# A change to a kernel

A Trainium2 kernel in raw Bass. Each change is traced through the code before it is run; then its result is given, and at the end why.

## The inputs

From the reference program:

~~~python
kernel_name = 'mk_xattn_ffn_d1_seqx_r2_07dc6f'
~~~

The reference program's inputs, by name, type and shape:

~~~text
x: float32 [4, 2048, 512]
ctx_1024: float32 [4, 154, 512]
mask_SxS2_ik0: int32 [2048, 154]
L0_xattn_Wq: float32 [16, 512, 32]
L0_xattn_Wk: float32 [16, 512, 32]
L0_xattn_Wv: float32 [16, 512, 32]
L0_xattn_Wo: float32 [512, 512]
L0_ffn_W1: float32 [512, 2048]
L0_ffn_b1: float32 [2048]
L0_ffn_A1: float32 [3, 512, 8]
L0_ffn_B1: float32 [3, 8, 2048]
L0_ffn_R1: float32 [512, 3]
L0_ffn_W2: float32 [2048, 512]
L0_ffn_b2: float32 [512]
L0_ffn_A2: float32 [3, 2048, 8]
L0_ffn_B2: float32 [3, 8, 512]
L0_ffn_R2: float32 [2048, 3]
~~~

## The kernel

This version passes the check below. Parts that the changes do not touch are left out, as marked.

~~~python
from contextlib import ExitStack
import concourse.bass as bass
from concourse import mybir
F32 = mybir.dt.float32
F32R = mybir.dt.float32r
I32 = mybir.dt.int32
ALU = mybir.AluOpType
ACT = mybir.ActivationFunctionType
AX = mybir.AxisListType
P = 128
B, S, D = 4, 2048, 512
KEYS, H = 154, 16
DK = D // H
F = 2048
E, R = 3, 8
EPS = 1e-5
C = D // P
G = C
HG = P // DK
LEFT = KEYS - P
TILE = 512
SUB = TILE // P
TILES = B * S // TILE
TILES_B = S // TILE
UNITS = G * SUB
PAIR = 2 * KEYS
ER = E * R
FC = F // P
MASKED = -3.0e38
Q = 32
AR = ER + E + 1
ARW = 2 * Q + 2
STACK = 3 * Q
LORA_LOADS = 2 * (E + 1) + 3 * 2 + 2 * 2
HI, LO = 0, 1
PARTS = ((HI, HI), (HI, LO), (LO, HI))
def raw(ap):
    return ap.bitcast(F32)
def held(engine, value):
    return value if isinstance(value, int) else engine.to_reg(value)
class Banks:
    def __init__(self, nc, stack):
        self.bank = [stack.enter_context(nc.psum_tensor(f"bank{i}", [P, 512], F32)) for i in range(8)]
    def __getitem__(self, i):
        return self.bank[i]
def prepare(nc, sem, banks, ident, sum_parts, wq, wo, ar, b2s, ctx, Wq, Wk, Wv, Wo, lora, k_parts, v_parts, b1_parts):
    A1, B1, R1, b1, A2, B2, R2, b2 = lora
    with ExitStack() as stack:
        def sb(name, shape, dt):
            return stack.enter_context(nc.sbuf_tensor(name, shape, dt))
# ... lines 51 to 82 left out
        USES = V0 + B + 1
# ... lines 84 to 101 left out
        WEIGHT_BEFORE = {C + 1: (0, 1), K0: (2,)}
        with nc.Block() as block:
            @block.sync
            def _(sp):
                sp.dma_start(ctx_main[:, :, :], ctx[:, 0:P, :].rearrange("b k d -> k b d")).then_inc(ctx_loaded, 16)
                for b in range(B):
                    sp.dma_start(ctx_left[b * LEFT:(b + 1) * LEFT, :], ctx[b, P:KEYS, :]).then_inc(ctx_loaded, 16)
                for w, t, s in ((Wk, wk_raw, wk_loaded), (Wq, wq_raw, wq_loaded)):
                    for c in range(C):
                        sp.dma_start(t[:, c, :].rearrange("p (h k) -> p h k", h=H),
                                     w[:, c * P:(c + 1) * P, :].rearrange("h p k -> p h k")).then_inc(s, 16)
                sp.wait_ge(lora_zero, 2)
                for c0, n, A, Rt in ((0, C, A1, R1), (C, FC, A2, R2)):
                    for e in range(E):
                        sp.dma_start(ar_raw[:, c0:c0 + n, e * R:(e + 1) * R],
                                     A[e, :, :].rearrange("(c p) r -> p c r", p=P)).then_inc(lora_loaded, 16)
                    sp.dma_start(ar_raw[:, c0:c0 + n, ER:ER + E],
                                 Rt.rearrange("(c p) e -> p c e", p=P)).then_inc(lora_loaded, 16)
                for q in range(3):
                    for cols, Bt in ((slice(0, F), B1), (slice(F, F + D), B2)):
                        sp.dma_start(b_raw[q * Q:q * Q + ER, cols],
                                     Bt.rearrange("e r h -> (e r) h")).then_inc(lora_loaded, 16)
                for q in range(2):
                    for cols, bt in ((slice(0, F), b1), (slice(F, F + D), b2)):
                        sp.dma_start(b_raw[q * Q + ER:q * Q + ER + 1, cols],
                                     bt.rearrange("(a h) -> a h", a=1)).then_inc(lora_loaded, 16)
                sp.wait_ge(bank_lo, V0)
                for i in (HI, LO):
                    for b in range(B):
                        sp.dma_start(k_parts[i, b, :, :, :], raw(k_out[:, i, :, b, :])).then_inc(parts_stored, 16)
                sp.wait_ge(bank_lo, USES)
                for i in (HI, LO):
                    sp.dma_start(v_parts[i, :, 0:P, :].rearrange("b k d -> k b d"),
                                 raw(v_out[:, :, i, :])).then_inc(parts_stored, 16)
                    for b in range(B):
                        sp.dma_start(v_parts[i, b, P:KEYS, :],
                                     raw(vl_out[b * LEFT:(b + 1) * LEFT, i, :])).then_inc(parts_stored, 16)
                sp.wait_ge(lora_lo, 2)
                sp.dma_start(b1_parts, raw(b1s[:, :])).then_inc(parts_stored, 16)
                sp.wait_ge(parts_stored, 16 * (2 * B + 2 + 2 * B + 1))
# ... lines 142 to 188 left out
            def _(act):
                for c in range(C):
                    act.dma_start(wv_raw[:, c, :].rearrange("p (h k) -> p h k", h=H),
                                  Wv[:, c * P:(c + 1) * P, :].rearrange("h p k -> p h k")).then_inc(wv_loaded, 16)
                act.dma_start(wo_raw[:, :, :], Wo.rearrange("(c p) d -> p c d", p=P)).then_inc(wo_loaded, 16)
                for u in range(USES):
                    for n in WEIGHT_BEFORE.get(u, ()):
                        src, dst, loaded = weights[n]
                        act.wait_ge(loaded, 16 * C)
                        nc.scalar.activation(dst[:, HI, :, :], src[:, :, :], ACT.Copy).then_inc(weight_hi, 1)
                    psum, parts = result(u)
                    act.wait_ge(bank_full, u + 1)
                    nc.scalar.activation(parts[HI], psum, ACT.Copy).then_inc(bank_hi, 1)
                act.wait_ge(lora_loaded, 16 * LORA_LOADS)
                act.wait_ge(lora_zero, 3)
                nc.scalar.activation(ar[:, :, 0:AR], ar_raw[:, :, :], ACT.Copy).then_inc(lora_hi, 1)
                nc.scalar.activation(b1s[:, :], b_raw[:, 0:F], ACT.Copy).then_inc(lora_hi, 1)
                nc.scalar.activation(b2s[:, :], b_raw[:, F:F + D], ACT.Copy).then_inc(lora_hi, 1)
            @block.vector
            def _(dve):
                for u in range(USES):
                    for n in WEIGHT_BEFORE.get(u, ()):
                        src, dst, loaded = weights[n]
                        dve.wait_ge(weight_hi, n + 1)
                        nc.vector.tensor_tensor(dst[:, LO, :, :], src[:, :, :], raw(dst[:, HI, :, :]),
                                                ALU.subtract).then_inc(weight_lo, 1)
                    psum, parts = result(u)
                    dve.wait_ge(bank_hi, u + 1)
                    nc.vector.tensor_tensor(parts[LO], psum, raw(parts[HI]), ALU.subtract).then_inc(bank_lo, 1)
                dve.wait_ge(lora_hi, 3)
                nc.vector.tensor_tensor(ar[:, :, Q:Q + AR], ar_raw[:, :, :], raw(ar[:, :, 0:AR]),
                                        ALU.subtract).then_inc(lora_lo, 1)
                for t, cols in ((b1s, slice(0, F)), (b2s, slice(F, F + D))):
                    nc.vector.tensor_tensor(t[Q:2 * Q, :], b_raw[Q:2 * Q, cols], raw(t[Q:2 * Q, :]),
                                            ALU.subtract).then_inc(lora_lo, 1)
            @block.gpsimd
            def _(pool):
                nc.gpsimd.memset(ident[:, :], 0.0).then_inc(ident_zero, 1)
                nc.gpsimd.memset(sum_parts[:, :], 0.0).then_inc(ident_zero, 1)
                pool.wait_ge(ident_zero, 2)
                nc.gpsimd.affine_select(out=ident[:, :], in_=ident[:, :], compare_op=ALU.not_equal, fill=1.0,
                                        base=0, pattern=[[-1, P]], channel_multiplier=1).then_inc(ident_ready, 1)
                nc.gpsimd.memset(ar_raw[:, :, :], 0.0).then_inc(lora_zero, 1)
                nc.gpsimd.memset(b_raw[:, :], 0.0).then_inc(lora_zero, 1)
                nc.gpsimd.memset(raw(ar[:, :, :]), 0.0).then_inc(lora_zero, 1)
                nc.gpsimd.affine_select(out=sum_parts[:, :], in_=sum_parts[:, :], compare_op=ALU.not_equal,
                                        fill=1.0, base=0, pattern=[[-1, AR]], channel_multiplier=1).then_inc(ident_zero, 1)
                pool.wait_ge(ident_zero, 3)
                nc.gpsimd.affine_select(out=sum_parts[:, :], in_=sum_parts[:, :], compare_op=ALU.not_equal,
                                        fill=1.0, base=-Q, pattern=[[-1, AR]], channel_multiplier=1).then_inc(ident_zero, 1)
                pool.wait_ge(bank_lo, C + 1)
                for i in (HI, LO):
                    for c in range(C):
                        last = nc.gpsimd.tensor_copy(
                            ctxT[:, i, c, :, P:KEYS],
                            raw(ctxT_left[:, i, c, :]).rearrange("p (b k) -> p b k", b=B))
                last.then_inc(left_copied, 1)
STEADY = {
    0: [("PV", -1, 2)],
    2: [("Q", 0, 1)],
    3: [("Q", 0, 2)],
    4: [("PV", -1, 3)],
    5: [("Y", -1, 0)],
    6: [("Y", -1, 1)],
    7: [("Y", -1, 2)],
    8: [("Y", -1, 3), ("PV", 0, 0)],
    9: [("Q", 0, 3)],
    10: [("A", 1, 0), ("A", 1, 1)],
    11: [("A", 1, 2), ("A", 1, 3)],
    12: [("PV", 0, 1)],
    13: [("Q", 1, 0)],
}
LAG = 3
STEPS = UNITS
BEFORE = {0: [("A", 0, c) for c in range(C)] + [("Q", 0, 0)]}
AFTER = {0: [("PV", 0, 2)], LAG - 1: [("PV", 0, 3)] + [("Y", 0, s) for s in range(SUB)]}
PLANS = {
# ... lines 266 to 272 left out
    turns, used = {}, []
    for kind in ("before", "first", "steady", "last", "after"):
# ... lines 275 to 279 left out
        if kind in ("first", "steady"):
            used = [(a, dt - 1, i) for a, dt, i in used]
            assert len(used) % 2 == 1
    return turns
def attention(nc, sem, banks, ident, wq, wo, x, mask, k_parts, v_parts, x1):
    with ExitStack() as stack:
        def sb(name, shape, dt):
            return stack.enter_context(nc.sbuf_tensor(name, shape, dt))
        keys = sb("keys", [P, 2, G, HG * KEYS], F32R)
        vals = sb("vals", [P, 2, G, HG, P], F32R)
        vals_left = sb("vals_left", [HG * LEFT, 2, G, P], F32R)
        xn = sb("xn", [P, SUB, D], F32)
        xres = sb("xres", [P, SUB, D], F32)
        xnT = sb("xnT", [P, 2, C, TILE], F32R)
        qT = sb("qT", [P, 2, 2, TILE], F32R)
# ... lines 295 to 303 left out
        oT = sb("oT", [P, 2, G, TILE], F32R)
# ... lines 305 to 313 left out
        score_bank = (banks[0], banks[1])
# ... lines 315 to 317 left out
        two_banks = (banks[6], banks[7])
# ... lines 319 to 321 left out
        keys_loaded, vals_loaded = sem("keys_loaded"), sem("vals_loaded")
# ... lines 323 to 336 left out
        full = {k: sem(f"{k}_full") for k in ("A", "Q", "Y", "PV")}
        hi = {k: sem(f"{k}_hi") for k in ("A", "Q", "PV")}
        lo = {k: sem(f"{k}_lo") for k in ("A", "Q", "PV")}
        y_added = sem("y_added")
        def count(t, i):
            return t * 4 + (i + 1)
        def units(t, n):
            return t * UNITS + (n + 1)
        turns = two_bank_plan()
        x_rows = x.rearrange("b (t s p) d -> (b t) p s d", s=SUB, p=P)
        x1_rows = x1.rearrange("(t s p) d -> t p s d", s=SUB, p=P)
        mask_rows = mask.rearrange("(t s p) k -> t p s k", s=SUB, p=P)
        def walk(kind, t, step):
            plan = PLANS[kind]
            steps = range(STEPS) if kind in ("first", "steady", "last") else range(LAG if kind == "after" else 1)
            for n in steps:
                if kind == "before":
                    late = None
                elif kind == "after":
                    late = (t, UNITS - LAG + n)
                elif n >= LAG:
                    late = (t, n - LAG)
                else:
                    late = None if kind == "first" else (t - 1, UNITS - LAG + n)
                step(n, late, [(a, t + dt, i, (a, dt, i)) for a, dt, i in plan.get(n, ())])
        def all_tiles(engine, tile):
            tile("before", 0)
            tile("first", 0)
            with engine.Fori(1, TILES - 1) as t:
                tile("steady", t)
            tile("last", TILES - 1)
            tile("after", TILES - 1)
        with nc.Block() as block:
            @block.sync
            def _(sp):
                def load_keys(b):
                    for i in (HI, LO):
                        for h in range(HG):
                            rows = slice(h * DK, (h + 1) * DK)
                            sp.dma_start(raw(keys[rows, i, :, h * KEYS:(h + 1) * KEYS]),
                                         k_parts[i, b, rows, :, :]).then_inc(keys_loaded, 16)
                def load_vals(b):
                    for i in (HI, LO):
                        for h in range(HG):
                            cols = slice(h * DK, (h + 1) * DK)
                            v = v_parts[i, b, :, :].rearrange("k (g c) -> k g c", g=G)
                            sp.dma_start(raw(vals[:, i, :, h, cols]), v[0:P, :, cols]).then_inc(vals_loaded, 16)
                            sp.dma_start(raw(vals_left[h * LEFT:(h + 1) * LEFT, i, :, cols]),
                                         v[P:KEYS, :, cols]).then_inc(vals_loaded, 16)
                def traffic(t, tb, ahead=True, new_batch=None):
                    sp.dma_start(xres[:, :, :], x_rows[t]).then_inc(xres_loaded, 16)
                    if ahead:
                        value = held(sp, count(t + 1, C - 1))
                        sp.wait_ge(ready, 3)
                        sp.wait_ge(full["A"], value)
                        sp.dma_start(xn[:, :, :], x_rows[t + 2]).then_inc(x_loaded, 16)
                    if new_batch is not None:
                        value = held(sp, units(t, UNITS - 1))
                        sp.wait_ge(ready, 3)
                        sp.wait_ge(scores_full, value)
                        load_keys(new_batch)
                    if ahead:
                        value = held(sp, t + 2)
                        sp.wait_ge(ready, 3)
                        sp.wait_ge(bias_done, value)
                        sp.dma_start(mask_in[:, :, :], mask_rows[(tb + 2) % TILES_B]).then_inc(mask_loaded, 16)
                    if new_batch is not None:
                        value = held(sp, count(t, G - 1))
                        sp.wait_ge(ready, 3)
                        sp.wait_ge(full["PV"], value)
                        load_vals(new_batch)
                    for s in range(SUB):
                        value = held(sp, count(t, s))
                        sp.wait_ge(ready, 3)
                        sp.wait_ge(y_added, value)
                        sp.dma_start(x1_rows[t, :, s, :], xres[:, s, :]).then_inc(x1_stored, 16)
                    value = held(sp, (t + 1) * 16 * SUB)
                    sp.wait_ge(ready, 3)
                    sp.wait_ge(x1_stored, value)
                sp.dma_start(xn[:, :, :], x_rows[0]).then_inc(x_loaded, 16)
                sp.dma_start(mask_in[:, :, :], mask_rows[0]).then_inc(mask_loaded, 16)
                sp.wait_ge(ready, 3)
                load_keys(0)
                load_vals(0)
                sp.wait_ge(full["A"], count(0, C - 1))
                sp.dma_start(xn[:, :, :], x_rows[1]).then_inc(x_loaded, 16)
                sp.wait_ge(bias_done, 1)
                sp.dma_start(mask_in[:, :, :], mask_rows[1]).then_inc(mask_loaded, 16)
                with sp.Fori(0, B - 1) as b:
                    for tb in range(TILES_B):
                        traffic(b * TILES_B + tb, tb, new_batch=b + 1 if tb == TILES_B - 1 else None)
                for tb in range(TILES_B):
                    traffic((B - 1) * TILES_B + tb, tb, ahead=tb < TILES_B - 2)
            @block.tensor
            def _(pe):
                def score(t, n):
                    g, s = n // SUB, n % SUB
                    if s == 0:
                        pe.wait_ge(lo["Q"], count(t, g))
                    if n == 0:
                        pe.wait_ge(keys_loaded, (t // TILES_B + 1) * (16 * 2 * HG))
                    if not (isinstance(t, int) and t == 0 and n == 0):
                        pe.wait_ge(scores_read, units(t, n - 1))
                    for m, (i, j) in enumerate(PARTS):
                        for p in range(2):
                            last = pe.matmul(score_bank[p][:, 0:PAIR], qT[:, g % 2, i, s * P:(s + 1) * P],
                                             keys[:, j, g, p * PAIR:(p + 1) * PAIR],
                                             start=(m == 0), stop=(m == 2))
                    last.then_inc(scores_full, 1)
                def transpose_probs(t, n):
                    g, s = n // SUB, n % SUB
                    early = isinstance(t, int) and t == 0
                    pe.wait_ge(probs_normed, units(t, n))
                    if not (early and n < 2):
                        pe.wait_ge(p_lo, units(t, n - 2))
                    if s == 0 and not (early and g == 0):
                        pe.wait_ge(left_lo, count(t, g - 1))
                    for h in range(HG):
                        pe.transpose(p_bank[n % 2][:, h * P:(h + 1) * P],
                                     normed[:, n % 4, h * P:(h + 1) * P], ident[:, :])
                    pe.transpose(left_bank[0:HG * LEFT, s * P:(s + 1) * P],
                                 normed[:, n % 4, HG * P:HG * KEYS], ident[:, :]).then_inc(p_full, 1)
                def stage(kind, what, t, i, rel):
                    if what == "PV":
                        pe.wait_ge(p_lo, units(t, SUB * i + SUB - 1))
                        pe.wait_ge(left_lo, count(t, i))
                        if i == 0:
                            pe.wait_ge(vals_loaded, (t // TILES_B + 1) * (16 * 4 * HG))
                        if not (isinstance(t, int) and t == 0 and i == 0):
                            pe.wait_ge(lo["PV"], count(t, i - 1))
                        m = 0
                        for h in range(HG + 1):
                            for a, b in PARTS:
# ... lines 470 to 472 left out
                                m += 1
                        last.then_inc(full["PV"], 1)
                        return
                    turn, before = turns[kind, rel]
                    bank = two_banks[turn]
                    if before is not None:
                        then = t - rel[1] + before[1]
                        pe.wait_ge(y_added if before[0] == "Y" else lo[before[0]], count(then, before[2]))
                    if what == "A":
                        if i == 0:
# ... lines 483 to 485 left out
                    elif what == "Q":
                        if i == 0:
                            pe.wait_ge(lo["A"], count(t, C - 1))
                        for m, (c, (a, b)) in enumerate((c, ab) for c in range(C) for ab in PARTS):
                            last = pe.matmul(bank[:, :], wq[:, a, c, i * P:(i + 1) * P], xnT[:, b, c, :],
                                             start=(m == 0), stop=(m == 3 * C - 1))
                    else:
                        if i == 0:
                            pe.wait_ge(lo["PV"], count(t, G - 1))
                        for m, (c, (a, b)) in enumerate((c, ab) for c in range(C) for ab in PARTS):
                            last = pe.matmul(bank[:, :], oT[:, a, c, i * P:(i + 1) * P], wo[:, b, c, :],
                                             start=(m == 0), stop=(m == 3 * C - 1))
                    last.then_inc(full[what], 1)
                def tile(kind, t):
                    def step(n, late, stages):
                        if kind in ("first", "steady", "last"):
                            score(t, n)
                        if late is not None:
                            transpose_probs(*late)
                        for s in stages:
                            stage(kind, *s)
                    walk(kind, t, step)
                all_tiles(pe, tile)
            @block.scalar
            def _(act):
                def split(psum, part, wait, value, done):
                    act.wait_ge(wait, value)
                    nc.scalar.activation(part, psum, ACT.Copy).then_inc(done, 1)
                def exps(t, n):
                    act.wait_ge(neg_done, units(t, n))
                    if not (isinstance(t, int) and t == 0 and n < 2):
                        act.wait_ge(probs_normed, units(t, n - 2))
                    for h in range(HG):
                        last = nc.scalar.activation(probs[:, n % 2, h, :], scores[:, n % 2, h, :], ACT.Exp,
                                                    bias=neg_top[:, n % 2, h:h + 1],
                                                    accum_out=total[:, n % 2, h:h + 1])
                    last.then_inc(exp_done, 1)
                def probs_hi(t, n):
                    g, s = n // SUB, n % SUB
                    if s == 0 and not (isinstance(t, int) and t == 0 and g < 2):
                        act.wait_ge(full["PV"], count(t, g - 2))
                    split(p_bank[n % 2][:, :].rearrange("p (h k) -> p h k", h=HG),
                          pT[:, g % 2, HI, :, s * P:(s + 1) * P], p_full, units(t, n), p_hi)
                    if s == SUB - 1:
                        split(left_bank[0:HG * LEFT, :], pT_left[:, g % 2, HI, :], p_full, units(t, n), left_hi)
                def tile(kind, t):
                    def step(n, late, stages):
                        if late is not None:
                            probs_hi(*late)
                        if kind in ("first", "steady", "last"):
                            exps(t, n)
                        for what, tt, i, rel in stages:
                            if what == "PV":
                                split(pv_bank[:, :], oT[:, HI, i, :], full[what], count(tt, i), hi[what])
                            elif what == "A":
                                split(two_banks[turns[kind, rel][0]][:, :], xnT[:, HI, i, :],
                                      full[what], count(tt, i), hi[what])
                            elif what == "Q":
                                split(two_banks[turns[kind, rel][0]][:, :], qT[:, i % 2, HI, :],
                                      full[what], count(tt, i), hi[what])
                    walk(kind, t, step)
                all_tiles(act, tile)
            @block.vector
            def _(dve):
                zeros = nc.vector.memset(raw(keys[:, :, :, :]), 0.0)
                zeros.then_inc(ready, 1)
                nc.vector.memset(minus_half[:, :], -0.5).then_inc(ready, 1)
                def split(psum, parts, wait, value, done):
                    dve.wait_ge(wait, value)
                    nc.vector.tensor_tensor(parts[LO], psum, raw(parts[HI]), ALU.subtract).then_inc(done, 1)
                def mask_bias(t):
                    dve.wait_ge(mask_loaded, (t + 1) * 16)
# ... lines 558 to 569 left out
                def read_scores(t, n):
# ... lines 571 to 586 left out
                    nc.vector.tensor_scalar(neg_top[:, n % 2, :], top[:, n % 2, :], -1.0,
                                            nan_row[:, n % SUB:n % SUB + 1], ALU.mult, ALU.add).then_inc(neg_done, 1)
                def invert(t, n):
                    dve.wait_ge(exp_done, units(t, n))
                    nc.vector.reciprocal(inv_total[:, n % 2, :], total[:, n % 2, :]).then_inc(inv_done, 1)
                def probs_lo(t, n):
                    g, s = n // SUB, n % SUB
                    split(p_bank[n % 2][:, :].rearrange("p (h k) -> p h k", h=HG),
                          [pT[:, g % 2, i, :, s * P:(s + 1) * P] for i in (HI, LO)], p_hi, units(t, n), p_lo)
                    if s == SUB - 1:
                        split(left_bank[0:HG * LEFT, :], [pT_left[:, g % 2, i, :] for i in (HI, LO)],
                              left_hi, count(t, g), left_lo)
                def row_stats(t, s):
                    if s == 0:
                        dve.wait_ge(x_loaded, (t + 1) * 16)
                    nc.vector.bn_stats(stats[:, s, :], xn[:, s, :]).then_inc(stats_step, 1)
                    first_step = held(dve, t * (2 * SUB) + (2 * s + 1))
                    dve.wait_ge(ready, 3)
                    dve.wait_ge(stats_step, first_step)
                    nc.vector.bn_aggr(moments[:, s, :], stats[:, s, :]).then_inc(stats_step, 1)
                    if s == SUB - 1:
                        dve.wait_ge(stats_step, (t + 1) * (2 * SUB))
                        nc.vector.tensor_scalar(var_eps[:, :], moments[:, :, 1], EPS, None,
                                                ALU.add).then_inc(var_done, 1)
                def tile(kind, t):
                    def step(n, late, stages):
                        if kind in ("first", "steady", "last"):
                            if n == 0:
                                mask_bias(t)
                            read_scores(t, n)
                            if n > 0:
                                invert(t, n - 1)
                        elif kind == "before":
                            for s in range(SUB):
                                row_stats(0, s)
                        if late is not None:
                            probs_lo(*late)
                        if kind in ("first", "steady") and 4 <= n < 4 + SUB:
                            row_stats(t + 1, n - 4)
                        for what, tt, i, rel in stages:
                            if what == "Y":
                                if i == 0:
                                    dve.wait_ge(xres_loaded, (tt + 1) * 16)
                                dve.wait_ge(full[what], count(tt, i))
                                nc.vector.tensor_tensor(xres[:, i, :], two_banks[turns[kind, rel][0]][:, :],
                                                        xres[:, i, :], ALU.add).then_inc(y_added, 1)
                            elif what == "PV":
                                split(pv_bank[:, :], [oT[:, j, i, :] for j in (HI, LO)],
                                      hi[what], count(tt, i), lo[what])
                            elif what == "A":
                                split(two_banks[turns[kind, rel][0]][:, :], [xnT[:, j, i, :] for j in (HI, LO)],
                                      hi[what], count(tt, i), lo[what])
                            else:
                                split(two_banks[turns[kind, rel][0]][:, :], [qT[:, i % 2, j, :] for j in (HI, LO)],
                                      hi[what], count(tt, i), lo[what])
                        if kind in ("first", "steady", "last") and n == UNITS - 1:
                            invert(t, n)
                    walk(kind, t, step)
                all_tiles(dve, tile)
            @block.gpsimd
            def _(pool):
                nc.gpsimd.memset(raw(vals[:, :, :, :, :]), 0.0)
                nc.gpsimd.memset(raw(vals_left[:, :, :, :]), 0.0).then_inc(ready, 1)
                def layer_norm(t):
                    pool.wait_ge(var_done, t + 1)
                    nc.gpsimd.tensor_tensor(rstd[:, :], var_eps[:, :], minus_half[:, :], ALU.pow).then_inc(rstd_done, 1)
                    tile_rstd = held(pool, t + 1)
                    pool.wait_ge(ready, 3)
                    pool.wait_ge(rstd_done, tile_rstd)
                    for s in range(SUB):
                        last = nc.gpsimd.tensor_scalar(xn[:, s, :], xn[:, s, :], moments[:, s, 0:1],
                                                       rstd[:, s:s + 1], ALU.subtract, ALU.mult)
                    last.then_inc(x_normed, 1)
                def normalise(t, n):
                    pool.wait_ge(inv_done, units(t, n))
                    if not (isinstance(t, int) and t == 0 and n < 4):
                        pool.wait_ge(p_full, units(t, n - 4))
                    inv = inv_total[:, n % 2, :].unsqueeze(2)
                    for a, b, c in ((0, P, 0), (P, KEYS, HG * P)):
                        last = nc.gpsimd.tensor_tensor(
                            normed[:, n % 4, c:c + HG * (b - a)].rearrange("p (h k) -> p h k", h=HG),
                            probs[:, n % 2, :, a:b], inv.to_broadcast([P, HG, b - a]), ALU.mult)
                    last.then_inc(probs_normed, 1)
                def tile(kind, t):
                    if kind == "before":
                        layer_norm(0)
                    if kind not in ("first", "steady", "last"):
                        return
                    for n in range(UNITS):
                        normalise(t, n)
                        if kind != "last" and n == 7:
                            layer_norm(t + 1)
                all_tiles(pool, tile)
def ffn(nc, sem, banks, ident, sum_parts, ar, b2s, W1, W2, b1_parts, x1, out):
    with ExitStack() as stack:
        def sb(name, shape, dt):
            return stack.enter_context(nc.sbuf_tensor(name, shape, dt))
# ... lines 684 to 725 left out
        GATE_STEPS = 9
        def blocks(t, j):
            return t * FC + (j + 1)
        def subs(t, s):
            return t * SUB + (s + 1)
# ... lines 731 to 733 left out
            return t * 2 + (2 if kind == "last" else 3)
        def first_nth(t):
            return 1 if isinstance(t, int) and t == 0 else t * 2
        w1_rows = W1.rearrange("(c p) f -> p c f", p=P)
        x1_rows = x1.rearrange("(t s p) d -> t p s d", s=SUB, p=P)
        out_rows = out.rearrange("b (t s p) d -> (b t) p s d", s=SUB, p=P)
        STATS = {0: 0, 2: 1, 4: 2, 6: 3}
        TURN = {1: 0, 3: 1, 5: 2, 7: 3}
        Z1, TURN_Z1, TURN_ZS1 = 9, 10, 14
        def all_tiles(engine, before, tile):
            before()
            tile("first", 0, 0)
            with engine.Fori(0, (TILES - 2) // 2) as pair:
                tile("steady", pair * 2 + 1, 1)
                tile("steady", pair * 2 + 2, 0)
            tile("last", TILES - 1, 1)
        with nc.Block() as block:
            @block.sync
            def _(sp):
                def load_x(t, s):
                    if not (isinstance(t, int) and t == 0 and s < 2):
                        value = held(sp, subs(t, s - 2))
                        sp.wait_ge(ready, 3)
                        sp.wait_ge(x_full, value)
                    sp.dma_start(xin[:, s % 2, :], x1_rows[t, :, s, :]).then_inc(xin_loaded[s % 2], 16)
                def tile(kind, t, parity):
                    if kind != "first":
                        for s in range(SUB):
                            value = held(sp, subs(t - 1, s))
                            sp.wait_ge(ready, 3)
                            sp.wait_ge(y_added, value)
                            sp.dma_start(out_rows[t - 1, :, s, :], xres[:, s, :]).then_inc(stored, 16)
                        value = held(sp, t * (16 * SUB))
                        sp.wait_ge(ready, 3)
                        sp.wait_ge(stored, value)
                    sp.dma_start(xres[:, :, :], x1_rows[t]).then_inc(xres_loaded, 16)
                    if kind == "steady":
                        for s in range(SUB):
                            load_x(t + 1, s)
                NEXT_X = {3: 0, 4: 1, 6: 2, 8: 3}
                def before():
                    load_x(0, 0)
                    load_x(0, 1)
                    for j in range(FC):
                        if j == 2:
                            load_x(0, 2)
                            load_x(0, 3)
                        if j in NEXT_X:
                            load_x(1, NEXT_X[j])
                        if j >= 2:
                            sp.wait_ge(w_lo, 2 * (j - 2) + 1)
                        sp.dma_start(xres[:, j % 2, :].rearrange("p (c f) -> p c f", c=C),
                                     w1_rows[:, :, j * P:(j + 1) * P]).then_inc(w_loaded[j % 2], 16)
                        if j >= 2:
                            sp.wait_ge(w_lo, 2 * (j - 2) + 2)
                        sp.dma_start(xres[:, 2 + j % 2, :], W2[j * P:(j + 1) * P, :]).then_inc(w_loaded[2 + j % 2], 16)
                        if j == 0:
                            sp.dma_start(raw(b1s[:, :]), b1_parts).then_inc(b1s_loaded, 16)
                    sp.wait_ge(w_lo, 2 * FC)
                all_tiles(sp, before, tile)
                for s in range(SUB):
                    sp.wait_ge(y_added, subs(TILES - 1, s))
                    sp.dma_start(out_rows[TILES - 1, :, s, :], xres[:, s, :]).then_inc(stored, 16)
                sp.wait_ge(stored, TILES * 16 * SUB)
# ... lines 798 to 868 left out
                def before():
                    for s in range(SUB):
                        turn_x(0, s)
                    z1(0, 0)
                    turn_z(0, 1)
                    turn_zs(0, 1)
                    f1(0, 0, 0)
                    f1(0, 1, 0)
                def tile(kind, t, parity):
                    more = kind != "last"
                    for j in range(FC):
                        f2(t, j)
                        if j + 2 < FC:
                            f1(t, j + 2, parity)
                        if more:
                            if j in TURN:
                                turn_x(t + 1, TURN[j])
                            elif j == Z1:
                                z1(t + 1, 1 - parity)
                            elif j == TURN_Z1:
                                turn_z(0, nth(kind, 0, t + 1))
                            elif j == TURN_ZS1:
                                turn_zs(0, nth(kind, 0, t + 1))
                    n = nth(kind, 1, t)
                    if more:
                        f1(t + 1, 0, 1 - parity, slice(0, 4))
                    turn_z(1, n)
                    if more:
                        f1(t + 1, 0, 1 - parity, slice(4, 3 * C + 1))
                        f1(t + 1, 1, 1 - parity, slice(0, 9))
                    turn_zs(1, n)
                    if more:
                        f1(t + 1, 1, 1 - parity, slice(9, 3 * C + 1))
                    lora2(n)
# ... lines 903 to 919 left out
                def exps(n):
                    act.wait_ge(gate_step, n * GATE_STEPS - (GATE_STEPS - 3))
                    nc.scalar.activation(g_exp[:, :, :], g_exp[:, :, :], ACT.Exp).then_inc(gate_exp, 1)
# ... lines 923 to 928 left out
                def before():
                    split_w(0)
                    for s in range(SUB):
                        x_part(0, s, 0)
                    copy_z(0, 1)
                    exps(1)
                    split_w(1)
                    copy_zs(0, 1)
                    relu(0, 0)
                    relu(0, 1)
                def tile(kind, t, parity):
                    more = kind != "last"
                    for j in range(FC):
                        if kind == "first" and j + 2 < FC:
                            split_w(j + 2)
                        if j + 2 < FC:
                            relu(t, j + 2)
                        if more:
                            if j in TURN:
                                x_part(t + 1, TURN[j], 1 - parity)
                            elif j == Z1:
                                copy_z(0, nth(kind, 0, t + 1))
                            elif j == TURN_Z1:
                                exps(nth(kind, 0, t + 1))
                            elif j == TURN_ZS1:
                                copy_zs(0, nth(kind, 0, t + 1))
                    n = nth(kind, 1, t)
                    copy_z(1, n)
                    exps(n)
                    if more:
                        relu(t + 1, 0)
                    copy_zs(1, n)
                    if more:
                        relu(t + 1, 1)
# ... lines 963 to 977 left out
                def row_stats(t, s):
                    v = t * (3 * SUB) + 3 * s
                    dve.wait_ge(xin_loaded[s % 2], t * (8 * SUB) + 16 * (s // 2 + 1))
                    nc.vector.bn_stats(stats[:, s % 2, :], xin[:, s % 2, :]).then_inc(stats_step, 1)
                    first_step = held(dve, v + 1)
                    dve.wait_ge(ready, 3)
                    dve.wait_ge(stats_step, first_step)
                    nc.vector.bn_aggr(moments[:, s % 2, :], stats[:, s % 2, :]).then_inc(stats_step, 1)
                    dve.wait_ge(stats_step, v + 2)
                    nc.vector.tensor_scalar(var_eps[:, s % 2:s % 2 + 1], moments[:, s % 2, 1:2], EPS, None,
                                            ALU.add).then_inc(stats_step, 1)
# ... lines 989 to 1001 left out
                    def after(k):
                        dve.wait_ge(gate_step, done + k)
# ... lines 1004 to 1031 left out
                def before():
                    row_stats(0, 0)
                    row_stats(0, 1)
                    split_w(0)
                    for s in range(SUB):
                        x_part(0, s, 0)
                        if s + 2 < SUB:
                            row_stats(0, s + 2)
                    route(0, 1)
                    split_w(1)
                    relu(0, 0)
                    relu(0, 1)
                def tile(kind, t, parity):
                    more = kind != "last"
                    for j in range(FC):
                        if kind == "first" and j + 2 < FC:
                            split_w(j + 2)
                        if more and j in STATS:
                            row_stats(t + 1, STATS[j])
                        if j + 2 < FC:
                            relu(t, j + 2)
                        if more:
                            if j in TURN:
                                x_part(t + 1, TURN[j], 1 - parity)
                            elif j == TURN_Z1:
                                route(0, nth(kind, 0, t + 1))
                    n = nth(kind, 1, t)
                    route(1, n)
                    if more:
                        relu(t + 1, 0)
                        relu(t + 1, 1)
                    dve.wait_ge(xres_loaded, (t + 1) * 16)
                    for s in range(SUB):
                        dve.wait_ge(y_full, subs(t, s))
                        nc.vector.tensor_tensor(xres[:, s, :], y_bank[s][:, :], xres[:, s, :],
                                                ALU.add).then_inc(y_added, 1)
                all_tiles(dve, before, tile)
            @block.gpsimd
            def _(pool):
                def layer_norm(t, s):
                    pool.wait_ge(stats_step, t * (3 * SUB) + (3 * s + 3))
                    nc.gpsimd.tensor_tensor(rstd[:, s % 2:s % 2 + 1], var_eps[:, s % 2:s % 2 + 1],
                                            minus_half[:, :], ALU.pow).then_inc(rstd_done, 1)
                    own_rstd = held(pool, subs(t, s))
                    pool.wait_ge(ready, 3)
                    pool.wait_ge(rstd_done, own_rstd)
                    nc.gpsimd.tensor_scalar(xin[:, s % 2, :], xin[:, s % 2, :], moments[:, s % 2, 0:1],
                                            rstd[:, s % 2:s % 2 + 1], ALU.subtract, ALU.mult).then_inc(x_normed, 1)
                for s in range(SUB):
                    layer_norm(0, s)
                with pool.Fori(1, TILES) as t:
                    for s in range(SUB):
                        layer_norm(t, s)
def build(nc, x, ctx, mask, Wq, Wk, Wv, Wo, W1, b1, A1, B1, R1, W2, b2, A2, B2, R2, out):
    k_parts = nc.dram_tensor("k_parts", (2, B, P, G, KEYS), F32, kind="Internal").ap()
    v_parts = nc.dram_tensor("v_parts", (2, B, KEYS, D), F32, kind="Internal").ap()
    b1_parts = nc.dram_tensor("b1_parts", (STACK, F), F32, kind="Internal").ap()
    x1 = nc.dram_tensor("x1", (B * S, D), F32, kind="Internal").ap()
    with ExitStack() as stack:
        def sem(name):
            return stack.enter_context(nc.semaphore(name))
        banks = Banks(nc, stack)
        ident = stack.enter_context(nc.sbuf_tensor("ident", [P, P], F32))
        sum_parts = stack.enter_context(nc.sbuf_tensor("sum_parts", [2 * Q, AR], F32))
        ar = stack.enter_context(nc.sbuf_tensor("ar", [P, C + FC, ARW], F32R))
        b2s = stack.enter_context(nc.sbuf_tensor("b2s", [STACK, D], F32R))
        with ExitStack() as first_two:
            wq = first_two.enter_context(nc.sbuf_tensor("wq", [P, 2, C, D], F32R))
            wo = first_two.enter_context(nc.sbuf_tensor("wo", [P, 2, C, D], F32R))
# ... lines 1101 to 1104 left out
_INS = ["x", "ctx_1024", "mask_SxS2_ik0", "L0_xattn_Wq", "L0_xattn_Wk", "L0_xattn_Wv", "L0_xattn_Wo",
        "L0_ffn_W1", "L0_ffn_b1", "L0_ffn_A1", "L0_ffn_B1", "L0_ffn_R1",
        "L0_ffn_W2", "L0_ffn_b2", "L0_ffn_A2", "L0_ffn_B2", "L0_ffn_R2"]
def kernel(**inputs):
# ... lines 1109 to 1114 left out
    for name in _INS:
        a = _np.ascontiguousarray(inputs[name])
        arrays[f"in_{name}_dram"] = a
        args.append(nc.dram_tensor(f"in_{name}_dram", a.shape, _mybir.dt.from_np(a.dtype), kind="ExternalInput").ap())
    args.append(nc.dram_tensor("out_0_dram", (B, S, D), F32, kind="ExternalOutput").ap())
# ... lines 1120 to 1123 left out
~~~

## The check

Each version is built for the chip and then run in the instruction-level simulator with its race detector on. The run must end, and the outputs must be finite and agree with the reference within bounds. A version can fail by a data race, a semaphore race, a deadlock, NaN or inf, wrong values, a read of memory that it has not written, or a refusal by the build. The simulator fills memory that was never written with NaN and refuses most reads of bytes that still belong to an earlier tile.

## Change 1, to the kernel above

~~~diff
--- before.py
+++ after.py
@@ -17,6 +17,7 @@
 C = D // P
 G = C
 HG = P // DK
+HALF = P // 2
 LEFT = KEYS - P
 TILE = 512
 SUB = TILE // P
@@ -245,18 +246,19 @@
                 last.then_inc(left_copied, 1)
 STEADY = {
     0: [("PV", -1, 2)],
-    2: [("Q", 0, 1)],
-    3: [("Q", 0, 2)],
-    4: [("PV", -1, 3)],
+    1: [("Q", 0, 1)],
+    3: [("PV", -1, 3)],
+    4: [("Q", 0, 2)],
     5: [("Y", -1, 0)],
     6: [("Y", -1, 1)],
-    7: [("Y", -1, 2)],
-    8: [("Y", -1, 3), ("PV", 0, 0)],
+    7: [("PV", 0, 0)],
+    8: [("Y", -1, 2)],
     9: [("Q", 0, 3)],
-    10: [("A", 1, 0), ("A", 1, 1)],
-    11: [("A", 1, 2), ("A", 1, 3)],
-    12: [("PV", 0, 1)],
-    13: [("Q", 1, 0)],
+    10: [("Y", -1, 3)],
+    11: [("A", 1, 0), ("A", 1, 1)],
+    12: [("A", 1, 2), ("A", 1, 3)],
+    13: [("PV", 0, 1)],
+    14: [("Q", 1, 0)],
 }
 LAG = 3
 STEPS = UNITS
@@ -285,7 +287,7 @@
     with ExitStack() as stack:
         def sb(name, shape, dt):
             return stack.enter_context(nc.sbuf_tensor(name, shape, dt))
-        keys = sb("keys", [P, 2, G, HG * KEYS], F32R)
+        keys = sb("keys", [P, 2, G, 2, PAIR], F32R)
         vals = sb("vals", [P, 2, G, HG, P], F32R)
         vals_left = sb("vals_left", [HG * LEFT, 2, G, P], F32R)
         xn = sb("xn", [P, SUB, D], F32)
@@ -346,10 +348,11 @@
         x_rows = x.rearrange("b (t s p) d -> (b t) p s d", s=SUB, p=P)
         x1_rows = x1.rearrange("(t s p) d -> t p s d", s=SUB, p=P)
         mask_rows = mask.rearrange("(t s p) k -> t p s k", s=SUB, p=P)
-        def walk(kind, t, step):
+        def walk(kind, t, step, engine_is_pe=False):
             plan = PLANS[kind]
             steps = range(STEPS) if kind in ("first", "steady", "last") else range(LAG if kind == "after" else 1)
             for n in steps:
+                found = plan.get(n, ()) if kind in ("before", "after") or engine_is_pe else plan.get(n - 1, ())
                 if kind == "before":
                     late = None
                 elif kind == "after":
@@ -358,7 +361,7 @@
                     late = (t, n - LAG)
                 else:
                     late = None if kind == "first" else (t - 1, UNITS - LAG + n)
-                step(n, late, [(a, t + dt, i, (a, dt, i)) for a, dt, i in plan.get(n, ())])
+                step(n, late, [(a, t + dt, i, (a, dt, i)) for a, dt, i in found])
         def all_tiles(engine, tile):
             tile("before", 0)
             tile("first", 0)
@@ -371,10 +374,11 @@
             def _(sp):
                 def load_keys(b):
                     for i in (HI, LO):
-                        for h in range(HG):
-                            rows = slice(h * DK, (h + 1) * DK)
-                            sp.dma_start(raw(keys[rows, i, :, h * KEYS:(h + 1) * KEYS]),
-                                         k_parts[i, b, rows, :, :]).then_inc(keys_loaded, 16)
+                        for p in range(2):
+                            for r in range(HG):
+                                h = 2 * p + r % 2
+                                sp.dma_start(raw(keys[r * DK:(r + 1) * DK, i, :, p, (r % 2) * KEYS:(r % 2 + 1) * KEYS]),
+                                             k_parts[i, b, h * DK:(h + 1) * DK, :, :]).then_inc(keys_loaded, 16)
                 def load_vals(b):
                     for i in (HI, LO):
                         for h in range(HG):
@@ -434,14 +438,13 @@
                     if s == 0:
                         pe.wait_ge(lo["Q"], count(t, g))
                     if n == 0:
-                        pe.wait_ge(keys_loaded, (t // TILES_B + 1) * (16 * 2 * HG))
+                        pe.wait_ge(keys_loaded, (t // TILES_B + 1) * (16 * 4 * HG))
                     if not (isinstance(t, int) and t == 0 and n == 0):
                         pe.wait_ge(scores_read, units(t, n - 1))
-                    for m, (i, j) in enumerate(PARTS):
-                        for p in range(2):
-                            last = pe.matmul(score_bank[p][:, 0:PAIR], qT[:, g % 2, i, s * P:(s + 1) * P],
-                                             keys[:, j, g, p * PAIR:(p + 1) * PAIR],
-                                             start=(m == 0), stop=(m == 2))
+                    for p in range(2):
+                        for j in (HI, LO):
+                            last = pe.matmul(score_bank[p][:, 0:PAIR], qT[:, g % 2, p, s * P:(s + 1) * P],
+                                             keys[:, j, g, p, :], start=(j == HI), stop=(j == LO))
                     last.then_inc(scores_full, 1)
                 def transpose_probs(t, n):
                     g, s = n // SUB, n % SUB
@@ -504,7 +507,7 @@
                             transpose_probs(*late)
                         for s in stages:
                             stage(kind, *s)
-                    walk(kind, t, step)
+                    walk(kind, t, step, engine_is_pe=True)
                 all_tiles(pe, tile)
             @block.scalar
             def _(act):
@@ -530,10 +533,6 @@
                         split(left_bank[0:HG * LEFT, :], pT_left[:, g % 2, HI, :], p_full, units(t, n), left_hi)
                 def tile(kind, t):
                     def step(n, late, stages):
-                        if late is not None:
-                            probs_hi(*late)
-                        if kind in ("first", "steady", "last"):
-                            exps(t, n)
                         for what, tt, i, rel in stages:
                             if what == "PV":
                                 split(pv_bank[:, :], oT[:, HI, i, :], full[what], count(tt, i), hi[what])
@@ -541,13 +540,20 @@
                                 split(two_banks[turns[kind, rel][0]][:, :], xnT[:, HI, i, :],
                                       full[what], count(tt, i), hi[what])
                             elif what == "Q":
-                                split(two_banks[turns[kind, rel][0]][:, :], qT[:, i % 2, HI, :],
-                                      full[what], count(tt, i), hi[what])
+                                bank = two_banks[turns[kind, rel][0]]
+                                act.wait_ge(full[what], count(tt, i))
+                                nc.scalar.activation(qT[0:HALF, i % 2, 0, :], bank[0:HALF, :], ACT.Copy)
+                                nc.scalar.activation(qT[HALF:P, i % 2, 1, :], bank[HALF:P, :],
+                                                     ACT.Copy).then_inc(hi[what], 1)
+                        if late is not None:
+                            probs_hi(*late)
+                        if kind in ("first", "steady", "last"):
+                            exps(t, n)
                     walk(kind, t, step)
                 all_tiles(act, tile)
             @block.vector
             def _(dve):
-                zeros = nc.vector.memset(raw(keys[:, :, :, :]), 0.0)
+                zeros = nc.vector.memset(raw(keys[:, :, :, :, :]), 0.0)
                 zeros.then_inc(ready, 1)
                 nc.vector.memset(minus_half[:, :], -0.5).then_inc(ready, 1)
                 def split(psum, parts, wait, value, done):
@@ -614,15 +620,9 @@
                             if n == 0:
                                 mask_bias(t)
                             read_scores(t, n)
-                            if n > 0:
-                                invert(t, n - 1)
                         elif kind == "before":
                             for s in range(SUB):
                                 row_stats(0, s)
-                        if late is not None:
-                            probs_lo(*late)
-                        if kind in ("first", "steady") and 4 <= n < 4 + SUB:
-                            row_stats(t + 1, n - 4)
                         for what, tt, i, rel in stages:
                             if what == "Y":
                                 if i == 0:
@@ -637,8 +637,18 @@
                                 split(two_banks[turns[kind, rel][0]][:, :], [xnT[:, j, i, :] for j in (HI, LO)],
                                       hi[what], count(tt, i), lo[what])
                             else:
-                                split(two_banks[turns[kind, rel][0]][:, :], [qT[:, i % 2, j, :] for j in (HI, LO)],
-                                      hi[what], count(tt, i), lo[what])
+                                bank = two_banks[turns[kind, rel][0]]
+                                dve.wait_ge(hi[what], count(tt, i))
+                                nc.vector.tensor_tensor(qT[HALF:P, i % 2, 0, :], bank[0:HALF, :],
+                                                        raw(qT[0:HALF, i % 2, 0, :]), ALU.subtract)
+                                nc.vector.tensor_tensor(qT[0:HALF, i % 2, 1, :], bank[HALF:P, :],
+                                                        raw(qT[HALF:P, i % 2, 1, :]), ALU.subtract).then_inc(lo[what], 1)
+                        if kind in ("first", "steady", "last") and n > 0:
+                            invert(t, n - 1)
+                        if late is not None:
+                            probs_lo(*late)
+                        if kind in ("first", "steady") and 1 <= n < 1 + SUB:
+                            row_stats(t + 1, n - 1)
                         if kind in ("first", "steady", "last") and n == UNITS - 1:
                             invert(t, n)
                     walk(kind, t, step)
@@ -674,7 +684,7 @@
                         return
                     for n in range(UNITS):
                         normalise(t, n)
-                        if kind != "last" and n == 7:
+                        if kind != "last" and n == 5:
                             layer_norm(t + 1)
                 all_tiles(pool, tile)
 def ffn(nc, sem, banks, ident, sum_parts, ar, b2s, W1, W2, b1_parts, x1, out):
@@ -737,9 +747,9 @@
         w1_rows = W1.rearrange("(c p) f -> p c f", p=P)
         x1_rows = x1.rearrange("(t s p) d -> t p s d", s=SUB, p=P)
         out_rows = out.rearrange("b (t s p) d -> (b t) p s d", s=SUB, p=P)
-        STATS = {0: 0, 2: 1, 4: 2, 6: 3}
-        TURN = {1: 0, 3: 1, 5: 2, 7: 3}
-        Z1, TURN_Z1, TURN_ZS1 = 9, 10, 14
+        STATS = {1: 0, 3: 1, 5: 2, 7: 3}
+        TURN = {3: 0, 5: 1, 7: 2, 9: 3}
+        Z1, TURN_Z1, TURN_ZS1 = 11, 12, 14
         def all_tiles(engine, before, tile):
             before()
             tile("first", 0, 0)
@@ -757,6 +767,9 @@
                         sp.wait_ge(x_full, value)
                     sp.dma_start(xin[:, s % 2, :], x1_rows[t, :, s, :]).then_inc(xin_loaded[s % 2], 16)
                 def tile(kind, t, parity):
+                    if kind == "steady":
+                        load_x(t + 1, 0)
+                        load_x(t + 1, 1)
                     if kind != "first":
                         for s in range(SUB):
                             value = held(sp, subs(t - 1, s))
@@ -768,9 +781,9 @@
                         sp.wait_ge(stored, value)
                     sp.dma_start(xres[:, :, :], x1_rows[t]).then_inc(xres_loaded, 16)
                     if kind == "steady":
-                        for s in range(SUB):
-                            load_x(t + 1, s)
-                NEXT_X = {3: 0, 4: 1, 6: 2, 8: 3}
+                        load_x(t + 1, 2)
+                        load_x(t + 1, 3)
+                NEXT_X = {3: 0, 4: 1, 8: 2, 10: 3}
                 def before():
                     load_x(0, 0)
                     load_x(0, 1)
~~~

### Trace

1. The hunks, in order.
 - HALF = 64 is added.
 - STEADY moves the Q, PV, Y and A stages: banks[6] and banks[7], pv_bank, oT, qT, xnT.
 - `keys` becomes [P, 2, G, 2, PAIR].
 - `walk` gives engines other than PE the plan of step n-1.
 - load_keys issues more DMAs on keys_loaded, and its wait value changes.
 - score uses two matmuls per bank instead of three.
 - PE passes engine_is_pe=True.
 - ACT runs its stages before probs_hi and exps, and Q is copied by halves into qT.
 - The memset of keys gets another index.
 - DVE runs stages before invert, probs_lo and row_stats; Q low parts go across halves; row_stats moves to steps 1..4.
 - Pool's layer_norm moves to n == 5.
 - In ffn, STATS, TURN, Z1, TURN_Z1, the place of load_x and NEXT_X change.

2. Keys and semaphore count. load_keys issues 2 * 2 * 4 = 16 DMAs, 256 in all. The wait is (t // 4 + 1) * (16 * 4 * 4) = 256 for batch 0 and 1024 for batch 3. Source and destination are both [32, 4, 154]. Keys take 2 * 4 * 2 * 308 * 4 = 19712 bytes per partition, the same as 2 * 4 * 616 * 4. The zeros outside the head columns come from the memset, counted in `ready`. This closes.

3. Do the packed rows match? For p = 0, qT rows 0..63 hold the high part of heads 0 and 1, and rows 64..127 hold their low part. Key rows r = 0..3 hold heads 0, 1, 0, 1. For p = 1, rows 64..127 hold the high part of heads 2 and 3, and rows 0..63 hold the low part. Key rows hold heads 2, 3, 2, 3. With j = HI then LO the sum is (qhi + qlo)(khi + klo). The values are right.

4. Are the half operands legal and ordered? DVE reads bank[0:64] and qT[0:64], and writes qT[64:128]. Only one input is PSUM, the inputs share a start partition, and the output starts on a quadrant boundary. ACT and DVE are strict FIFO by the Trainium skill's PSUM page, and the increment sits on the second instruction of each pair. DVE waits for hi["Q"]; score waits for lo["Q"]. The bytes that ACT and DVE write are disjoint. No fault is found.

5. qT reuse. Q(0, 2) at PE step 4 replaces slot 0, whose group 0 was scored at steps 0..3. Q(0, 3) at step 9 replaces slot 1, whose group 1 was scored at 4..7. Q(1, 0) at step 14 replaces slot 0, whose group 2 was scored at 8..11. ACT writes only after full["Q"], which follows those matmuls in PE order. This closes.

6. The two banks. A steady tile has 12 uses, four each of Q, Y and A. From 5 in "before", "first" adds 8, giving 13, and odd parity holds. two_bank_plan is partly left out, so its exact choice is not judged. A(1, 2) at step 12 can need lo A(1, 0), which DVE does at its step 12 after read_scores(12); PE has already issued score(12). No cycle arises there.

7. oT reuse. `oT = sb("oT", [P, 2, G, TILE], F32R)` has no slot for the tile. Every Y stage reads all four chunks: `oT[:, a, c, i * P:(i + 1) * P]` for c in range(C). Every PV stage ends in ACT writing `oT[:, HI, i, :]` and DVE writing the low part, all 512 columns. So PV(t, 0) may be drained only when Y(t-1, 3) has read chunk 0. Does the new plan keep this?
 The new order on PE in a steady tile is Y(-1, 0) at 5, Y(-1, 1) at 6, PV(0, 0) at 7, Y(-1, 2) at 8, Q(0, 3) at 9, Y(-1, 3) at 10.
 The old plan put PV(0, 0) after Y(-1, 3) in step 8, so full["PV"] carried the Y reads with it.

8. Run t = 1. PE step 7 increments full["PV"] to count(1, 0) = 5. ACT at its step 8 takes that plan entry: `act.wait_ge(wait, value)` with full["PV"] >= 5, then it writes oT[:, HI, 0, :]. That is its only wait for the write.
 PE step 8 does score(1, 8), transpose_probs(1, 5), then Y(0, 2), which reads oT[:, HI, 0, 256:384].
 Could a PE wait order the read after ACT's write? score(1, 8) waits for scores_read of unit 7 and lo["Q"] of group 2. transpose_probs waits for probs_normed of unit 5 and p_lo of unit 3, both reached without ACT's step 8 stage. Y with i = 2 has no lo["PV"] wait, and its bank predecessor is Y(0, 0), added at DVE step 6.
 Could an ACT wait order the write after the read? full["Y"] is never waited on by ACT. Neither side orders the other, so it is an unordered read and write of SBUF.

9. Y(0, 3) at step 10 has bank predecessor Y(0, 2), added on DVE at step 9, after DVE's step 8 low split of PV(1, 0). So it reads tile 1's chunk 0, and x1 for those rows would also be wrong in value. The race at Y(0, 2) comes before it.

10. The "after" walk is not shifted. At n = 2 the late unit is 15 and the stage is PV(15, 3). PE waits there for p_lo of unit 15. ACT now takes the PV stage first and waits for full["PV"], and only then would run probs_hi(15, 15); DVE has the same order. PE, ACT and DVE form a cycle. It is certain, but it stands at the end of the last of 16 tiles.

11. The moved statistics. row_stats(t + 1) at steps 1..4 waits for x_loaded, whose DMA follows full["A"] of tile t, itself behind the previous layer norm. Pool at n == 5 waits for var_done. This closes. The ffn moves depend partly on left-out helpers (turn_x, x_part, z1 waits), and no verdict rests on them.

12. Two schedule-independent faults are expected: the oT conflict from the first steady tile, and the hang in "after" of the last tile. The wrong value at Y(0, 3) follows the race. The forecast is that the race detector reports the oT access in tile 1 long before the hang is reached.

Verdict before the run: it fails with a data race (chance of passing: 2 in 100).

### Result

The version failed with a data race.

~~~text
RaceCondition: Single-core race (core 0)
WRITE(oT) without proper synchronization with prior op READ(oT) which is PE instruction #619, but this WRITE is only synchronized with PE instructions through #608.
Prior Instruction I-1569 :  PE Matmult out=[dt.float32@bank7_set:[[512, 128], [1, 512]]] in=[dt.float32r@wo_set+2048:[[4096, 128], [1, 512]], dt.float32r@oT_set+256:[[4096, 128], [1, 128]]] start_tensor_calc=False stop_tensor_calc=False tile_size=(128, 128) tile_position=(0, 0) 
Current Instruction I-2549 : ACT Activation wait:S[PV_full]>=R[Activation_tmp_2546] out=[dt.float32r@oT_set:[[4096, 128], [1, 512]]] in=[dt.float32@bank5_set:[[512, 128], [1, 512]], 0, 1, 0] func=ActivationFunctionType.Copy  update:S[PV_hi]++1
~~~

## Trying a fix

Steps 7 and 8 found it: ACT's wait on `PV_full` reaches PE #608, while Y(0, 2), #619, reads `oT_set+256`. PV(0, 0) must follow Y(-1, 3). Step 10's hang needs the one-step shift in "after" too, with one step more for the last drain.

~~~diff
--- before.py
+++ after.py
@@ -252,8 +252,7 @@
     5: [("Y", -1, 0)],
     6: [("Y", -1, 1)],
-    7: [("PV", 0, 0)],
     8: [("Y", -1, 2)],
     9: [("Q", 0, 3)],
-    10: [("Y", -1, 3)],
+    10: [("Y", -1, 3), ("PV", 0, 0)],
     11: [("A", 1, 0), ("A", 1, 1)],
     12: [("A", 1, 2), ("A", 1, 3)],
@@ -351,11 +350,11 @@
         def walk(kind, t, step, engine_is_pe=False):
             plan = PLANS[kind]
-            steps = range(STEPS) if kind in ("first", "steady", "last") else range(LAG if kind == "after" else 1)
+            steps = range(STEPS) if kind in ("first", "steady", "last") else range(LAG + 1 if kind == "after" else 1)
             for n in steps:
-                found = plan.get(n, ()) if kind in ("before", "after") or engine_is_pe else plan.get(n - 1, ())
+                found = plan.get(n, ()) if kind == "before" or engine_is_pe else plan.get(n - 1, ())
                 if kind == "before":
                     late = None
                 elif kind == "after":
-                    late = (t, UNITS - LAG + n)
+                    late = (t, UNITS - LAG + n) if n < LAG else None
                 elif n >= LAG:
                     late = (t, n - LAG)
~~~

`full["PV"]` for chunk 0 now follows every Y read of oT, and the order of the two-bank uses stays. ACT drains PV(0, 0) at step 11 just before probs_hi of unit 8 needs its pT slot, so no cycle forms. In "after", probs_hi and probs_lo of unit 15 precede the drain of PV(15, 3). The main remaining risk is the ffn moves, which likely hold but rest on left-out helpers. Chance of passing: 85 in 100.

The patched version passed the check.

The pass confirms that the two edits together let the run end without the race. It does not show that step 10's hang would have come, since neither edit ran alone, and the patched version was not run on a chip. The patch cures the `oT` fault. PV(0, 0) moves from step 7 to step 10, so its place ahead of the last two Y stages is given up; the packed scores and the shifted drains stay.

## Why change 1 failed

The deciding rule comes from the code: `oT` has one slot, so the semaphore that releases its next write must follow the last Y read. Before the change, `("Y", -1, 3), ("PV", 0, 0)` in one step gave that order. The Trainium skill's TensorE page says matmuls complete in program order, which lets `full["PV"]` carry those reads.

On a chip nothing would hold ACT back from overwriting the old tile's chunk.

The trace in hindsight. The forecast was right. Steps 7 and 8 decided it, naming both the write of `oT[:, HI, 0, :]` and the Y(0, 2) read. The bank predecessors in steps 8 and 9 rest on `two_bank_plan`, partly left out, though step 6 declined to judge its choice; the race does not need them.

Step 10's hang was not run. It follows from the unshifted "after" walk: before they split unit 15, ACT waits for `full["PV"]` of PV(15, 3) and DVE for `hi["PV"]` of it. The patched version lacks that order, since the other engines take `plan.get(n - 1, ())` there too, over LAG + 1 steps. It also lacks step 9's overwrite. The pass clears step 11's ffn doubts in the simulator only.

To carry over. When a schedule table is reordered, list for each buffer slot that is written again every stage that reads it, and check that something the next write waits for is ordered after the last of those reads.
